# A change to a kernel

A Trainium2 kernel in Tile for eight cores. Each change is traced through the code before it is run; then its result is given, and at the end why.

## The inputs

From the reference program:

~~~python
kernel_name = 'mk_decoder_postln_d1_seqx_r8_25c900'
~~~

The reference program's inputs, by name, type and shape, before any split over the cores:

~~~text
x: bfloat16 [8, 256, 256]
ctx_512: bfloat16 [8, 64, 64]
L0_attn_Wq: bfloat16 [256, 256]
L0_attn_bq: bfloat16 [256]
L0_attn_Wk: bfloat16 [256, 256]
L0_attn_bk: bfloat16 [256]
L0_attn_Wv: bfloat16 [256, 256]
L0_attn_bv: bfloat16 [256]
L0_attn_Wo: bfloat16 [256, 256]
L0_attn_bo: bfloat16 [256]
L0_attn_latent_keys: bfloat16 [64, 256]
L0_xattn_Wq: bfloat16 [2048, 256]
L0_xattn_w_kc_q: bfloat16 [16, 128, 192]
L0_xattn_w_kc_kv: bfloat16 [16, 128, 64]
L0_xattn_W_qr: bfloat16 [16, 192, 64]
L0_xattn_W_kr: bfloat16 [16, 64, 64]
L0_xattn_Wo: bfloat16 [256, 2048]
L0_ffn_w1: bfloat16 [1024, 256]
L0_ffn_g1: bfloat16 [256]
L0_ffn_w2: bfloat16 [1024, 256]
L0_ffn_g2: bfloat16 [256]
L0_ffn_w3: bfloat16 [256, 1024]
L0_ffn_g3: bfloat16 [1024]
~~~

## The kernel

This version passes the check below.

~~~python
import math
import numpy as np
import concourse.bass as bass
import concourse.tile as tile
from concourse import mybir
BF = mybir.dt.bfloat16
F32 = mybir.dt.float32
A = mybir.AluOpType
AF = mybir.ActivationFunctionType
X = mybir.AxisListType.X
ALL = ("core_a", "core_b", "hbm")
FP16 = mybir.dt.float16
OFF = 1536.0
ATH = 0.5 * math.log(3.0)
ORDER = """
*6 Q Q Q Q S0 W S0 W S1 S0 W S0 W K C S0 S0 *3 W S1 S0 S1 S0 S0 *3 L S1 S1 *2 L S1 A0 L A0 S1 L S1 S1 L A0 L A1 A0 A1
*4 K A0 F A1 F K K A1 K K A1 F F
X0 X0 X0 X0 K K X0 K K X1 X0 X1 X0 X1 X1 X0 X1 F X1 X0 X1 X0 *4 X1 X1 silu
H0 X1 *3 H0 *3 H0 H1 H0 H1 H0 H1 H0 H1 H0 H1 H1 H1
"""
def input_shard_spec():
    return {
        "x": (ALL, None, None),
        "ctx_512": (ALL, None, None),
        "L0_xattn_Wq": (ALL, None),
        "L0_xattn_w_kc_q": (ALL, None, None),
        "L0_xattn_w_kc_kv": (ALL, None, None),
        "L0_xattn_W_qr": (ALL, None, None),
        "L0_xattn_W_kr": (ALL, None, None),
        "L0_xattn_Wo": (None, ALL),
        "L0_ffn_w1": (ALL, None),
        "L0_ffn_w2": (ALL, None),
        "L0_ffn_w3": (None, ALL),
    }
def _consts():
    p = np.arange(128)
    ident = np.eye(128)
    bdm = 0.25 * (p[:, None] // 16 == np.arange(8)[None, :])
    hh = p // 64
    h16 = np.arange(16)[None, :]
    same = p[:, None] % 16 == h16
    selx = -1.0 * (same & (p[:, None] < 32))
    selt = -0.5 * (same & (p[:, None] >= 32) & (p[:, None] < 64))
    seln = -1.0 * (same & ((p[:, None] < 16) | ((p[:, None] >= 32) & (p[:, None] < 48))))
    sd = np.stack([(h16 == (2 * j + hh)[:, None]) for j in range(8)], 1).reshape(128, 128)
    return np.concatenate([ident, bdm, selx, selt, seln, sd], 1).astype(np.float32)
def _rope():
    inv = 1.0 / 10000.0 ** (np.arange(0, 64, 2, dtype=np.float32) / np.float32(64))
    f = np.arange(64, dtype=np.float32)[:, None] * inv[None, :]
    sin = np.repeat(np.sin(f), 2, axis=-1)
    cos = np.repeat(np.cos(f), 2, axis=-1)
    sin[:, :32] *= -1.0
    return np.concatenate([cos, sin], 1).astype(np.float32)
def kernel(tc, ins, outs):
    nc = tc.nc
    V, S, G, T, SY = nc.vector, nc.scalar, nc.gpsimd, nc.tensor, nc.sync
    import ml_dtypes
    cdat = nc.inline_tensor(_consts().astype(ml_dtypes.bfloat16), name="cst")
    rdat = nc.inline_tensor(_rope(), name="ropet")
    groups = [list(range(8))]
    with (
        tc.sbuf_pool(name="sb", bufs=1) as sb,
        tc.sbuf_pool(name="wk", bufs=2) as wk,
        tc.psum_pool(name="ps", bufs=3) as ps,
    ):
        heat = [0]
        def bank(tag, dt=F32):
            w = 512 if dt == F32 else 1024
            b = ps.tile([128, w], dt, tag="bank_" + tag, name="bank_" + tag, bufs=2 if tag == "w" else 3)
            for _ in range(heat[0]):
                T.matmul(b[:].bitcast(F32), warm[:, 0:128], warm[:], start=True, stop=True)
            heat[0] = 0
            return b
        TG = ("a", "b")
        S.preload_act_table_set("natural_log_exp_and_others")
        def load(eng, name, shape, src, dt=BF):
            t = sb.tile(shape, dt, name=name)
            eng.dma_start(out=t[:], in_=src)
            return t
        cst = load(SY, "cst_sb", [128, 312], cdat[:, :])
        xs = load(S, "xs", [128, 2, 256], ins["x"][0].rearrange("(t p) d -> p t d", p=128))
        wq = load(SY, "wq", [128, 2, 256], ins["L0_attn_Wq"].rearrange("(t p) d -> p t d", p=128))
        lat = load(S, "lat", [64, 256], ins["L0_attn_latent_keys"][:, :])
        bqv = sb.tile([128, 2, 2], BF, name="bqv")
        SY.dma_start(out=bqv[:, 0, :], in_=ins["L0_attn_bq"].rearrange("(t p) -> p t", p=128))
        xwq = load(G, "xwq", [128, 2, 256], ins["L0_xattn_Wq"].rearrange("(h k) d -> k h d", h=2))
        wkq = load(G, "wkq", [128, 2, 192], ins["L0_xattn_w_kc_q"].rearrange("h k q -> k h q"))
        wkr = load(S, "wkr", [64, 2, 64], ins["L0_xattn_W_kr"].rearrange("h c r -> c h r"))
        wqr = load(S, "wqr", [96, 4, 64], ins["L0_xattn_W_qr"].rearrange("h (c q) r -> q (h c) r", c=2))
        xwo = load(SY, "xwo", [128, 2, 256], ins["L0_xattn_Wo"].rearrange("(t p) k -> p t k", p=128))
        wkv = load(G, "wkv", [128, 2, 64], ins["L0_xattn_w_kc_kv"].rearrange("h k c -> k h c"))
        wo = load(SY, "wo", [128, 2, 256], ins["L0_attn_Wo"].rearrange("(t p) d -> p t d", p=128))
        kv = load(SY, "kv", [64, 64], ins["ctx_512"][0])
        rope = load(SY, "rope", [64, 128], rdat[:, :], F32)
        wv = load(SY, "wv", [128, 2, 256], ins["L0_attn_Wv"].rearrange("(t p) d -> p t d", p=128))
        wn = sb.tile([128, 3, 256], BF, name="wn")
        SY.dma_start(out=wn[:, 0, :], in_=ins["L0_ffn_w1"][:, :])
        SY.dma_start(out=wn[:, 1, :], in_=ins["L0_ffn_w2"][:, :])
        SY.dma_start(
            out=wn[:, 2, :].rearrange("p (t h) -> p t h", t=2),
            in_=ins["L0_ffn_w3"].rearrange("(t p) h -> p t h", p=128),
        )
        SY.dma_start(out=bqv[:, 1, :], in_=ins["L0_attn_bv"].rearrange("(t p) -> p t", p=128))
        bo = load(SY, "bo", [128, 256], ins["L0_attn_bo"][:].partition_broadcast(128))
        g12 = sb.tile([128, 2, 256], BF, name="g12")
        SY.dma_start(out=g12[:, 0, :], in_=ins["L0_ffn_g1"][:].partition_broadcast(128))
        SY.dma_start(out=g12[:, 1, :], in_=ins["L0_ffn_g2"][:].partition_broadcast(128))
        g3 = load(SY, "g3", [128, 1024], ins["L0_ffn_g3"][:].partition_broadcast(128))
        ident = cst[:, 0:128]
        bdm = cst[:, 128:136]
        m_x = cst[:, 136:152]
        m_t = cst[:, 152:168]
        m_n = cst[:, 168:184]
        m_sd = cst[:, 184:312].rearrange("p (j h) -> p j h", j=8)
        def const(shape, val, dt=F32, name="k", eng=None):
            t = sb.tile(shape, dt, name=name)
            (eng or G).memset(t[:], val)
            return t
        def bc(ap, n):
            return ap.unsqueeze(2).to_broadcast([ap.shape[0], ap.shape[1], n])
        warm = const([128, 512], 0.0, BF, name="warm", eng=V)
        ones_f = const([128, 128], 1.0, name="ones_f", eng=V)
        asr = const([128, 4], 0.0, name="asr", eng=V)
        eps5 = const([128, 1], 1e-5, name="eps5", eng=V)
        off = const([128, 1], OFF, name="off", eng=V)
        noff = const([128, 1], -OFF, name="noff", eng=V)
        wkrT = const([128, 128], 0.0, BF, name="wkrT", eng=V)
        KB = const([128, 128], 0.0, BF, name="KB", eng=V)
        sts = [const([128, 128], 0.0, BF, name=f"st{i}", eng=V) for i in range(4)]
        lds = [const([128, 128], 0.0, BF, name=f"lds{i}", eng=V) for i in range(2)]
        mhalf = const([128, 1], -0.5, name="mhalf")
        selx = sb.tile([128, 16, 64], BF, name="selx")
        selt = sb.tile([128, 16, 64], BF, name="selt")
        seln = sb.tile([128, 16, 64], BF, name="seln")
        seld = sb.tile([128, 8, 8, 16], BF, name="seld")
        id16 = sb.tile([128, 128], FP16, name="id16")
        gma = sb.tile([128, 8, 512], BF, name="gma")
        asa = sb.tile([1, 8, 4], F32, name="asa")
        twa = sb.tile([128, 8, 768], BF, name="twa")
        oa = sb.tile([128, 2, 8, 256], BF, name="oa")
        def evac(eng, dst, src):
            (eng.copy if eng is S else eng.tensor_copy)(dst, src)
        def tr(dst, src, n=128):
            T.transpose(dst, src, ident[0:n, 0:n])
        def tr4(src, tag, eng, name):
            dst = sb.tile([128, 2, 256], BF, name=name)
            b = bank(tag, BF)
            for t in range(2):
                for c in range(2):
                    tr(b[:, c * 256 + t * 128:c * 256 + t * 128 + 128], src[:, t, c * 128:(c + 1) * 128])
            evac(eng, dst[:].rearrange("p c n -> p (c n)"), b[:, 0:512])
            return dst
        st_ = {}
        BD = sb.tile([128, 2, 8, 64], BF, name="BD")
        bqf = sb.tile([128, 2], F32, name="bqf")
        QT = sb.tile([128, 2, 256], BF, name="QT")
        sT = sb.tile([128, 2, 128], BF, name="sT")
        gm = sb.tile([128, 2, 256], BF, name="gm")
        a1 = sb.tile([96, 4, 256], BF, name="a1")
        a2 = sb.tile([128, 256], BF, name="a2")
        xwoT = sb.tile([128, 2, 256], BF, name="xwoT")
        asum = sb.tile([128, 3], F32, name="asum")
        wT = sb.tile([128, 3, 256], BF, name="wT")
        wvo = sb.tile([128, 2, 256], BF, name="wvo")
        LW = sb.tile([128, 8, 256], BF, name="LW")
        PT = sb.tile([128, 8, 256], BF, name="PT")
        x1h = sb.tile([128, 2, 256], BF, name="x1h")
        x1l = sb.tile([128, 2, 256], BF, name="x1l")
        x1T = sb.tile([128, 2, 256], BF, name="x1T")
        kr = sb.tile([64, 2, 64], BF, name="kr")
        k1 = sb.tile([64, 64], F32, name="k1")
        k2 = sb.tile([64, 64], F32, name="k2")
        GK = sb.tile([128, 2, 1024], BF, name="GK")
        VM = sb.tile([128, 8, 256], BF, name="VM")
        sm = sb.tile([128, 4], F32, name="sm")
        sw = sb.tile([128, 3], F32, name="sw")
        th = sb.tile([128, 3], F32, name="th")
        nth = sb.tile([128, 3], F32, name="nth")
        la = sb.tile([128, 2, 3], F32, name="la")
        alp = sb.tile([128, 3], F32, name="alp")
        tw = sb.tile([128, 3, 256], BF, name="tw")
        x2 = sb.tile([128, 2, 256], F32, name="x2")
        xqT = sb.tile([128, 2, 2, 256], BF, name="xqT")
        xo = sb.tile([128, 2, 256], BF, name="xo")
        def send(i, dst, src):
            recv = cc.sems[i]
            inc = cc.remote_dma_broadcast_einops(dst, src, remote_sem=recv, repeat="R p f -> S p R f")
            cc.wait_inc(recv, inc, acquire=[dst])
        def gen_q():
            st_["xT"] = tr4(xs, "a", V, "xT")
            V.tensor_copy(bqf[:], bqv[:, 0, :])
            yield
            wqT = tr4(wq, "b", S, "wqT")
            yield
            b = bank("w", BF)
            for g in range(2):
                tr(b[:, g * 64:g * 64 + 64], lat[:, g * 128:(g + 1) * 128], 64)
            for g in range(2):
                V.tensor_tensor(
                    BD[:, g], b[:, g * 64:g * 64 + 64].unsqueeze(1).to_broadcast([128, 8, 64]), bc(bdm, 64), A.mult
                )
            yield
            for g in range(2):
                b = bank("a")
                for c in range(2):
                    T.matmul(b[:, 0:256], wqT[:, c, g * 128:(g + 1) * 128], st_["xT"][:, c, :],
                             start=(c == 0), stop=(c == 1))
                if g == 0:
                    S.activation(QT[:, g, :], b[:, 0:256], AF.Identity, bias=bqf[:, g:g + 1])
                else:
                    V.tensor_scalar(QT[:, g, :], b[:, 0:256], bqf[:, g:g + 1], None, A.add)
            yield
        def gen_s(t):
            v8 = wk.tile([128, 16, 8], F32, name="v8")
            bb = []
            for g in range(2):
                b = bank(TG[t])
                bb.append(b)
                T.matmul(b[:], QT[:, g, t * 128:(t + 1) * 128],
                         BD[:, g].rearrange("p h l -> p (h l)"), start=True, stop=True)
            yield
            for g in range(2):
                for u in range(2):
                    for h in range(4 * u, 4 * u + 4):
                        V.max(out=v8[:, g * 8 + h, :], in_=bb[g][:, h * 64:(h + 1) * 64])
                    yield
            d4 = wk.tile([128, 16, 4], F32, name="d4")
            V.tensor_tensor(d4[:], v8[:, :, 0:4], v8[:, :, 0:1].to_broadcast([128, 16, 4]), A.subtract)
            cm = wk.tile([128, 2, 16], F32, name="cm")
            V.tensor_tensor(cm[:, 1, :], v8[:, :, 3], v8[:, :, 4], A.add)
            e4 = wk.tile([128, 16, 4], F32, name="e4")
            S.activation(e4[:], d4[:], AF.Exp)
            yield
            s4 = wk.tile([128, 16], F32, name="s4")
            V.tensor_reduce(s4[:], e4[:], axis=X, op=A.add)
            l4 = wk.tile([128, 16], F32, name="l4")
            S.activation(l4[:], s4[:], AF.Ln)
            yield
            V.tensor_tensor(cm[:, 0, :], v8[:, :, 0], l4[:], A.add)
            st4 = sts[t][:, 0:64].rearrange("p (a b h) -> p a b h", a=2, b=2)
            V.tensor_copy(st4[:, :, 0, :], cm[:])
            V.tensor_tensor(st4[:, :, 1, :], cm[:], st4[:, :, 0, :], A.subtract)
            yield
            b = bank(TG[t], BF)
            tr(b[:, 0:128], sts[t][:])
            S.copy(sT[:, t, :], b[:, 0:128])
            yield
        def gen_w():
            for h in range(2):
                b = bank("w")
                for c in range(2):
                    T.matmul(b[0:96, c * 256:(c + 1) * 256], wkq[:, h, c * 96:(c + 1) * 96], xwq[:, h, :],
                             start=True, stop=True)
                S.copy(a1[:, 2 * h:2 * h + 2, :].rearrange("p c n -> p (c n)"), b[0:96, :])
                yield
            b = bank("b", BF)
            tr(b[:, 0:64], wkr[:].rearrange("c h r -> c (h r)"), 64)
            for h in range(2):
                hs = slice(h * 64, (h + 1) * 64)
                S.copy(wkrT[hs, h * 64:(h + 1) * 64], b[hs, 0:64])
            yield
            b = bank("w", BF)
            for h in range(2):
                for t in range(2):
                    tr(b[:, h * 256 + t * 128:h * 256 + t * 128 + 128], xwo[:, t, h * 128:(h + 1) * 128])
            S.copy(xwoT[:].rearrange("p c n -> p (c n)"), b[:, 0:512])
            yield
            b = bank("w")
            for h in range(2):
                hs = slice(h * 64, (h + 1) * 64)
                for c in range(2):
                    T.matmul(b[hs, 0:256], wqr[:, 2 * h + c, :], a1[:, 2 * h + c, :], start=(c == 0), stop=(c == 1))
            S.copy(a2[:], b[:, 0:256])
            b = bank("w")
            for h in range(2):
                T.matmul(b[h * 64:(h + 1) * 64, 256:512], wkv[:, h, :], xwoT[:, h, :], start=True, stop=True)
            T.matmul(b[:, 0:256], wkrT[:], a2[:], start=True, stop=True)
            S.copy(gm[:].rearrange("p a n -> p (a n)"), b[:])
            send(0, gma[:], gm[:].rearrange("p a n -> p (a n)"))
            yield
        def gen_f():
            V.tensor_reduce(asum[:], wn[:], axis=X, op=A.add, apply_absolute_value=True)
            b = bank("w")
            T.matmul(b[:, 0:3], ones_f[:], asum[:], start=True, stop=True)
            V.tensor_copy(asr[:, 0:3], b[:, 0:3])
            send(1, asa[:], asr[0:1, :])
            yield
            b = bank("w", BF)
            for i in range(2):
                for c in range(2):
                    tr(b[:, (i * 2 + c) * 128:(i * 2 + c + 1) * 128], wn[:, i, c * 128:(c + 1) * 128])
            for c in range(2):
                tr(b[:, (4 + c) * 128:(5 + c) * 128], wn[:, 2, c * 128:(c + 1) * 128])
            V.tensor_copy(wT[:].rearrange("p c n -> p (c n)"), b[:, 0:768])
            yield
            b = bank("w")
            T.matmul(b[:, 0:32], ones_f[0:1, :], asa[:].rearrange("p r f -> p (r f)"), start=True, stop=True)
            V.tensor_reduce(sm[:], b[:, 0:32].rearrange("p (r f) -> p f r", r=8), axis=X, op=A.add)
            G.tensor_scalar(sw[:], sm[:, 0:3], 1.0 / (1024 * 256), None, A.mult)
            G.tensor_scalar(th[:], sw[:], 1e-8, ATH, A.add, A.mult)
            G.tensor_scalar(nth[:], th[:], -1.0, None, A.mult)
            yield
            for i in range(3):
                lt = wk.tile([128, 256], BF, name="lt")
                V.tensor_scalar(lt[:], wT[:, i, :], nth[:, i:i + 1], None, A.is_lt)
                V.scalar_tensor_tensor(tw[:, i, :], wT[:, i, :], th[:, i:i + 1], lt[:], A.is_gt, A.subtract)
            send(2, twa[:], tw[:].rearrange("p a n -> p (a n)"))
            yield
            S.activation(la[:, 0, :], sw[:], AF.Ln, bias=1.0)
            S.activation(la[:, 1, :], sw[:], AF.Ln, bias=1.0, scale=-1.0)
            G.tensor_tensor(alp[:], la[:, 0, :], la[:, 1, :], A.subtract)
            G.tensor_scalar(alp[:], alp[:], 0.5 / 127.0, None, A.mult)
            yield
        def gen_l():
            woT = st_["woT"] = tr4(wo, "w", S, "woT")
            yield
            b = bank("w")
            for c in range(2):
                for i in range(2):
                    T.matmul(b[:, c * 256:(c + 1) * 256], wv[:, i, c * 128:(c + 1) * 128], woT[:, i, :],
                             start=(i == 0), stop=(i == 1))
            S.copy(wvo[:].rearrange("p c n -> p (c n)"), b[:])
            yield
            for jj in range(4):
                b = bank("w")
                for k in range(2):
                    j = jj * 2 + k
                    T.matmul(b[:, k * 256:(k + 1) * 256],
                             BD[:, j // 4, (j % 4) * 2:(j % 4) * 2 + 2, :].rearrange("p h l -> p (h l)"),
                             woT[:, j // 4, :], start=True, stop=True)
                dst = LW[:, jj * 2:jj * 2 + 2, :].rearrange("p j n -> p (j n)")
                if jj % 2:
                    V.tensor_scalar(dst, b[:], 4.0, None, A.mult)
                else:
                    S.mul(dst, b[:], 4.0)
                yield
        def gen_a(t):
            tk = slice(t * 128, (t + 1) * 128)
            y = None
            for q in range(2):
                be = bank(TG[t])
                bt = bank(TG[t])
                for bb, sel in ((be, selx), (bt, selt)):
                    for k in range(4):
                        j = q * 4 + k
                        lh = BD[:, q, 2 * k:2 * k + 2, :].rearrange("p h l -> p (h l)")
                        T.matmul(bb[:, k * 128:(k + 1) * 128], lh, QT[:, q, tk], start=True, stop=False)
                        T.matmul(bb[:, k * 128:(k + 1) * 128],
                                 sel[:, 2 * j:2 * j + 2, :].rearrange("p h l -> p (h l)"),
                                 sT[:, t, :], start=False, stop=True)
                ex = wk.tile([128, 4, 128], BF, name="ex")
                S.activation(ex[:].rearrange("p a b -> p (a b)"), be[:], AF.Exp)
                V.scalar_tensor_tensor(
                    PT[:, q * 4:q * 4 + 4, tk], bt[:].rearrange("p (a b) -> p a b", a=4), 0.0,
                    ex[:], A.is_ge, A.mult)
                yield
            y = bank(TG[t])
            o = y[:, 0:256]
            T.matmul(o, ident, bo[:], start=True, stop=False)
            for i in range(2):
                T.matmul(o, bqv[:, 1, i:i + 1].to_broadcast([128, 128]), st_["woT"][:, i, :], start=False, stop=False)
            T.matmul(o, ident, xs[:, t, :], start=False, stop=False)
            for c in range(2):
                T.matmul(o, st_["xT"][:, c, tk], wvo[:, c, :], start=False, stop=False)
            for j in range(4):
                T.matmul(o, PT[:, j, tk], LW[:, j, :], start=False, stop=False)
            yield
            for j in range(4, 8):
                T.matmul(o, PT[:, j, tk], LW[:, j, :], start=False, stop=(j == 7))
            mv = bn(o)
            ln = wk.tile([128, 1], F32, name="ln")
            S.activation(ln[:], mv[:, 1:2], AF.Ln, bias=eps5[:])
            rs = wk.tile([128, 1], F32, name="rs1")
            S.activation(rs[:], ln[:], AF.Exp, scale=-0.5)
            V.tensor_scalar(x1h[:, t, :], o, mv[:, 0:1], rs[:], A.subtract, A.mult)
            yield
            b = bank(TG[t], BF)
            for c in range(2):
                tr(b[:, c * 128:c * 128 + 128], x1h[:, t, c * 128:(c + 1) * 128])
            S.copy(x1T[:, :, tk], b[:, 0:256].rearrange("p (c n) -> p c n", c=2))
            nm = affine(mv, rs, "nm1")
            xf = wk.tile([128, 256], F32, name="xf")
            S.activation(xf[:], o, AF.Identity, bias=nm[:], scale=rs[:])
            G.tensor_tensor(x1l[:, t, :], xf[:], x1h[:, t, :], A.subtract)
            yield
        def bn(src):
            st6 = wk.tile([128, 6], F32, name="st6")
            V.bn_stats(st6[:], src)
            mv = wk.tile([128, 2], F32, name="mv")
            V.bn_aggr(mv[:], st6[:])
            return mv
        def rsqrt(name, var, mul, add):
            ve = wk.tile([128, 1], F32, name=name + "v")
            G.tensor_scalar(ve[:], var, mul, add, A.mult, A.add)
            rs = wk.tile([128, 1], F32, name=name)
            G.tensor_tensor(rs[:], ve[:], mhalf[:], A.pow)
            return rs
        def affine(mv, rs, name):
            nm = wk.tile([128, 1], F32, name=name)
            G.tensor_scalar(nm[:], mv[:, 0:1], rs[:], -1.0, A.mult, A.mult)
            return nm
        def gen_k():
            G.tensor_tensor(k1[:], kv[:], rope[:, 0:64], A.mult)
            G.tensor_tensor(k2[:, 0:32], kv[:, 32:64], rope[:, 64:96], A.mult)
            G.tensor_tensor(k2[:, 32:64], kv[:, 0:32], rope[:, 96:128], A.mult)
            G.tensor_tensor(kr[:], k1[:].unsqueeze(1).to_broadcast([64, 2, 64]),
                            k2[:].unsqueeze(1).to_broadcast([64, 2, 64]), A.add)
            yield
            b = bank("w", BF)
            tr(b[:, 0:64], kr[:].rearrange("l h c -> l (h c)"), 64)
            for h in range(2):
                hs = slice(h * 64, (h + 1) * 64)
                S.copy(KB[hs, h * 64:(h + 1) * 64], b[hs, 0:64])
            yield
            for q in range(2):
                for c in range(2):
                    b = bank("w")
                    for k in range(4):
                        j = q * 4 + k
                        T.matmul(b[:, k * 128:(k + 1) * 128], gma[:, j, c * 128:(c + 1) * 128], KB[:],
                                 start=True, stop=True)
                    evac(V if c else S, GK[:, c, q * 512:(q + 1) * 512], b[:])
                    yield
            for jj in range(4):
                b = bank("w")
                T.matmul(b[:], KB[:], gma[:, 2 * jj:2 * jj + 2, 256:512], start=True, stop=True)
                S.copy(VM[:, 2 * jj:2 * jj + 2, :].rearrange("p j n -> p (j n)"), b[:])
                yield
        def gen_x(t):
            tk = slice(t * 128, (t + 1) * 128)
            st = sts[2 + t]
            bs = []
            for q in range(2):
                b = bank(TG[t])
                for c in range(2):
                    T.matmul(b[:], x1T[:, c, tk], GK[:, c, q * 512:(q + 1) * 512], start=(c == 0), stop=(c == 1))
                V.tensor_reduce(st[:, q * 8:q * 8 + 8], b[:].rearrange("p (h l) -> p h l", h=8), axis=X, op=A.max)
            yield
            b = bank(TG[t], BF)
            mT = wk.tile([128, 128], BF, name="mT")
            E = wk.tile([128, 8, 128], BF, name="E")
            for q in range(2):
                bs.append(bank(TG[t]))
                for k in range(4):
                    j = q * 4 + k
                    for c in range(2):
                        T.matmul(bs[q][:, k * 128:(k + 1) * 128], GK[:, c, j * 128:(j + 1) * 128], x1T[:, c, tk],
                                 start=(c == 0 and k == 0), stop=False, skip_group_check=True)
                yield
            tr(b[:, 0:128], st[:])
            S.copy(mT[:], b[:, 0:128])
            yield
            for q in range(2):
                for k in range(4):
                    j = q * 4 + k
                    T.matmul(bs[q][:, k * 128:(k + 1) * 128],
                             selx[:, 2 * j:2 * j + 2, :].rearrange("p h l -> p (h l)"), mT[:],
                             start=False, stop=True, skip_group_check=True)
                S.activation(E[:, q * 4:q * 4 + 4, :].rearrange("p a b -> p (a b)"), bs[q][:], AF.Exp)
            yield
            b = bank(TG[t])
            for j in range(8):
                T.matmul(b[:, 0:128], seld[:, j].rearrange("p a h -> p (a h)"), E[:, j, :],
                         start=(j == 0), stop=(j == 7))
            ld = wk.tile([128, 128], F32, name="ld")
            S.activation(ld[:], b[:, 0:128], AF.Ln)
            V.tensor_copy(lds[t][0:64, :], ld[0:64, :])
            V.tensor_tensor(lds[t][32:64, :], ld[32:64, :], lds[t][32:64, :], A.subtract)
            yield
            P2 = wk.tile([128, 8, 128], BF, name="P2")
            for q in range(2):
                for k in range(4):
                    j = q * 4 + k
                    T.matmul(bs[q][:, k * 128:(k + 1) * 128],
                             seln[:, 2 * j:2 * j + 2, :].rearrange("p h l -> p (h l)"), lds[t][:],
                             start=False, stop=True, skip_group_check=True)
                S.activation(P2[:, q * 4:q * 4 + 4, :].rearrange("p a b -> p (a b)"), bs[q][:], AF.Exp)
            yield
            b = bank(TG[t])
            y = b[:, 0:256]
            T.matmul(y, ident, x1h[:, t, :], start=True, stop=False)
            T.matmul(y, ident, x1l[:, t, :], start=False, stop=False)
            for j in range(8):
                T.matmul(y, P2[:, j, :], VM[:, j, :], start=False, stop=(j == 7))
            mv = bn(y)
            rr = rsqrt("rr", mv[:, 1:2], 1.0 + 1e-8, 1e-13)
            xg = wk.tile([128, 2, 256], F32, name="xg")
            for i in range(2):
                V.scalar_tensor_tensor(xg[:, i, :], y, mv[:, 0:1], g12[:, i, :], A.subtract, A.mult)
            mx = wk.tile([128, 2], F32, name="mx")
            V.tensor_reduce(mx[:], xg[:], axis=X, op=A.max, apply_absolute_value=True)
            rs = rsqrt("rs2", mv[:, 1:2], 1.0, 1e-5)
            nm = affine(mv, rs, "nm2")
            yield
            cl = wk.tile([128, 2], F32, name="cl")
            V.tensor_scalar(cl[:], mx[:], rr[:], 1e-4, A.mult, A.max)
            rc = wk.tile([128, 2], F32, name="rc")
            V.reciprocal(rc[:], cl[:])
            cs = wk.tile([128, 2], F32, name="cs")
            V.tensor_scalar(cs[:], rc[:], rr[:], 127.0, A.mult, A.mult)
            dd = wk.tile([128, 2], F32, name="dd")
            G.tensor_tensor(dd[:], cl[:], alp[:, 0:2], A.mult)
            z = wk.tile([128, 2, 256], FP16, name="z")
            zc = wk.tile([128, 2, 256], FP16, name="zc")
            for i in range(2):
                V.tensor_scalar(z[:, i, :], xg[:, i, :], cs[:, i:i + 1], OFF, A.mult, A.add)
            V.tensor_scalar(zc[:], z[:], OFF - 128.0, OFF + 127.0, A.max, A.min)
            S.activation(x2[:, t, :], y, AF.Identity, bias=nm[:], scale=rs[:])
            st_["dd", t] = dd
            yield
            b = bank(TG[t], FP16)
            for i in range(2):
                for c in range(2):
                    T.transpose(b[:, (i * 2 + c) * 128:(i * 2 + c + 1) * 128], zc[:, i, c * 128:(c + 1) * 128], id16[:])
            for i in range(2):
                (V.tensor_scalar(xqT[:, i, :, tk], b[:, i * 256:(i + 1) * 256].rearrange("p (c n) -> p c n", c=2),
                                 -OFF, None, A.add) if i == 0 else
                 S.activation(xqT[:, i, :, tk], b[:, i * 256:(i + 1) * 256].rearrange("p (c n) -> p c n", c=2),
                              AF.Identity, bias=noff[:]))
            yield
        def gen_ff(t):
            tk = slice(t * 128, (t + 1) * 128)
            dd = st_["dd", t]
            h = wk.tile([128, 1024], F32, name="h")
            ss = wk.tile([128, 2], F32, name="ss")
            hg = wk.tile([128, 1024], F32, name="hg")
            mxh = wk.tile([128, 2], F32, name="mxh")
            for q in range(2):
                hs = slice(q * 512, (q + 1) * 512)
                p = (bank(TG[t]), bank("w"))
                for i in range(2):
                    for c in range(2):
                        T.matmul(p[i][:], xqT[:, i, c, tk],
                                 twa[:, q * 4:q * 4 + 4, i * 256 + c * 128:i * 256 + c * 128 + 128],
                                 start=(c == 0), stop=(c == 1))
                a = wk.tile([128, 512], F32, name="a")
                S.activation(a[:], p[0][:], AF.Silu, scale=dd[:, 0:1])
                V.scalar_tensor_tensor(h[:, hs], a[:], dd[:, 1:2], p[1][:], A.mult, A.mult)
                yield
                sq = wk.tile([128, 512], BF, name="sq")
                S.activation(sq[:], h[:, hs], AF.Square, accum_out=ss[:, q:q + 1])
                (V if q else G).tensor_tensor(hg[:, hs], h[:, hs], g3[:, hs], A.mult)
            for q in range(2):
                V.tensor_reduce(mxh[:, q:q + 1], hg[:, q * 512:(q + 1) * 512], axis=X, op=A.max,
                                apply_absolute_value=True)
            mh = wk.tile([128, 1], F32, name="mh")
            V.tensor_tensor(mh[:], mxh[:, 0:1], mxh[:, 1:2], A.max)
            s1 = wk.tile([128, 1], F32, name="s1")
            G.tensor_tensor(s1[:], ss[:, 0:1], ss[:, 1:2], A.add)
            r = rsqrt("r2", s1[:], 1.0 / 1024, 1e-8)
            yield
            cl = wk.tile([128, 1], F32, name="cl2")
            V.tensor_scalar(cl[:], mh[:], r[:], 1e-4, A.mult, A.max)
            rc = wk.tile([128, 1], F32, name="rc2")
            V.reciprocal(rc[:], cl[:])
            cs = wk.tile([128, 1], F32, name="cs2")
            V.tensor_scalar(cs[:], rc[:], r[:], 127.0, A.mult, A.mult)
            d3 = wk.tile([128, 1], F32, name="d3")
            G.tensor_tensor(d3[:], cl[:], alp[:, 2:3], A.mult)
            z = wk.tile([128, 1024], FP16, name="z2")
            zc = wk.tile([128, 1024], FP16, name="zc2")
            S.activation(z[:, 0:512], hg[:, 0:512], AF.Identity, bias=off[:], scale=cs[:])
            V.tensor_scalar(z[:, 512:1024], hg[:, 512:1024], cs[:], OFF, A.mult, A.add)
            for q in (1, 0):
                V.tensor_scalar(zc[:, q * 512:(q + 1) * 512], z[:, q * 512:(q + 1) * 512],
                                OFF - 128.0, OFF + 127.0, A.max, A.min)
            yield
            hqT = wk.tile([128, 8, 128], BF, name="hqT")
            for q in (1, 0):
                b = bank(TG[t], FP16)
                for k in range(4):
                    T.transpose(b[:, k * 128:(k + 1) * 128], zc[:, (q * 4 + k) * 128:(q * 4 + k + 1) * 128], id16[:])
                dst = hqT[:, q * 4:q * 4 + 4, :].rearrange("p a b -> p (a b)")
                if q:
                    V.tensor_scalar(dst, b[:, 0:512], -OFF, None, A.add)
                else:
                    S.activation(dst, b[:, 0:512], AF.Identity, bias=noff[:])
            yield
            b = bank(TG[t])
            o = b[:, 0:256]
            for n, k in enumerate((4, 5, 6, 7, 0, 1, 2, 3)):
                T.matmul(o, hqT[:, k, :], twa[:, k, 512:768], start=(n == 0), stop=(n == 7))
            y = wk.tile([128, 256], F32, name="y")
            V.scalar_tensor_tensor(y[:], o, d3[:], x2[:, t, :], A.mult, A.add)
            mv = bn(y[:])
            rs = rsqrt("rs3", mv[:, 1:2], 1.0, 1e-5)
            yield
            V.tensor_scalar(xo[:, t, :], y[:], mv[:, 0:1], rs[:], A.subtract, A.mult)
            send(3 + t, oa[:, t], xo[:, t, :])
            SY.dma_start(out=ov[t], in_=oa[:, t])
            yield
        ov = outs[0][:, :, :].rearrange("b (t p) d -> t p b d", p=128)
        gens = {}
        mk = {"Q": gen_q, "W": gen_w, "F": gen_f, "L": gen_l, "K": gen_k}
        for t in "01":
            mk["S" + t] = lambda t=int(t): gen_s(t)
            mk["A" + t] = lambda t=int(t): gen_a(t)
            mk["X" + t] = lambda t=int(t): gen_x(t)
            mk["H" + t] = lambda t=int(t): gen_ff(t)
        with tc.collective(
            replica_groups=groups, shared_outs=[gma[:], asa[:], twa[:], oa[:, 0], oa[:, 1]], sems=5
        ) as cc:
            G.tensor_copy(selx[:], bc(m_x, 64))
            G.tensor_copy(selt[:], bc(m_t, 64))
            with tc.manual_schedule(engines={mybir.EngineType.PE, mybir.EngineType.Activation,
                                             mybir.EngineType.DVE, mybir.EngineType.Pool}):
                for tok in ORDER.split():
                    if tok == "C":
                        G.tensor_copy(seln[:], bc(m_n, 64))
                        G.tensor_copy(seld[:], m_sd.unsqueeze(2).to_broadcast([128, 8, 8, 16]))
                        G.tensor_copy(id16[:], ident)
                    elif tok[0] == "*":
                        heat[0] = int(tok[1:])
                    elif tok == "silu":
                        S.preload_act_table_set("silu_and_others")
                    else:
                        if tok not in gens:
                            gens[tok] = mk[tok]()
                        next(gens[tok])
~~~

## The check

Each version is built for the chip and then run in the instruction-level simulator with its race detector on. The run must end, and the outputs must be finite and agree with the reference within bounds. A version can fail by a data race, a semaphore race, a deadlock, NaN or inf, wrong values, a read of memory that it has not written, or a refusal by the build. The simulator fills memory that was never written with NaN and refuses most reads of bytes that still belong to an earlier tile. Tile gives a tile its slot at its first write; tiles of one tag take their slots in the order in which the code first writes them, while other ready work may be reordered; a deadlock over slots is found when the kernel is built.

## Change 1, to the kernel above

~~~diff
--- before.py
+++ after.py
@@ -13,10 +13,10 @@
 OFF = 1536.0
 ATH = 0.5 * math.log(3.0)
 ORDER = """
-*6 Q Q Q Q S0 W S0 W S1 S0 W S0 W K C S0 S0 *3 W S1 S0 S1 S0 S0 *3 L S1 S1 *2 L S1 A0 L A0 S1 L S1 S1 L A0 L A1 A0 A1
-*4 K A0 F A1 F K K A1 K K A1 F F
-X0 X0 X0 X0 K K X0 K K X1 X0 X1 X0 X1 X1 X0 X1 F X1 X0 X1 X0 *4 X1 X1 silu
-H0 X1 *3 H0 *3 H0 H1 H0 H1 H0 H1 H0 H1 H0 H1 H1 H1
+*6 Q Q Q Q S0 W S0 W S1 S0 W S0 W K C K S0 S0 W L S1 S0 W S1 S0 L S0 L S1 S1 S1 L F A0 L S1 A0 S1 L S1 A0 A1 A0 A1 F
+K K A0 A1 K K A1 K K K K A1
+X0 X0 X0 F F X0 X1 X0 X1 X0 X1 X1 X0 X1 F X1 X0 X1 X0 X1 X0 X1 silu
+H0 X1 H0 H0 H1 H0 H1 H0 H1 H0 H1 H0 H1 H1 H1
 """
 def input_shard_spec():
     return {
@@ -271,6 +271,7 @@
                 for c in range(2):
                     T.matmul(b[hs, 0:256], wqr[:, 2 * h + c, :], a1[:, 2 * h + c, :], start=(c == 0), stop=(c == 1))
             S.copy(a2[:], b[:, 0:256])
+            yield
             b = bank("w")
             for h in range(2):
                 T.matmul(b[h * 64:(h + 1) * 64, 256:512], wkv[:, h, :], xwoT[:, h, :], start=True, stop=True)
~~~

### Trace

1. Diff hunks, in order.
   - ORDER is rewritten: `*6` stays and every other `*n` goes. The second `K` moves just after `C`, the `L` and `F` steps move relative to S and A, and `F F` (third and fourth) fall inside X0. Touched: bank tags a (3 slots), b (3), w (2), the `wk` tags (2 slots), and the places of the `send` calls among the steps.
   - gen_w gains a `yield` after `S.copy(a2[:], b[:, 0:256])`. Touched: the number of W steps and tag w.

2. Would a token call `next` on an exhausted generator, or leave work undone? Yields: gen_q 4; gen_s 1+4+1+1+1+1 = 9; gen_w 2+1+1+1(new)+1 = 6; gen_f 5; gen_l 1+1+4 = 6; gen_a 2+1+1+1 = 5; gen_k 1+1+4+4 = 10; gen_x 1+2+7 = 10; gen_ff 2+5 = 7. New tokens: Q 4, S0 9, S1 9, W 6, K 2+8 = 10, L 6, F 2+2+1 = 5, A0 4+1, A1 2+3, X0 10, X1 9+1, H0 7, H1 7. Every count matches, so the send in W6 and both output stores run.

3. Is anything read before its writer in the new text order? First line: S0(9) writes `sT[:,0]` before A0(1), and S1(9) precedes A1(1). L1 to L6 write woT, wvo and LW before A0(3), which reads `LW[:, 0:4]`. C writes seln, seld and id16 ahead of X. K2 transposes kr from K1. KB's off-diagonal blocks hold the memset zeros, and K3 reads KB later.
   W5 writes a2; W6 reads it with wkrT (W3) and xwoT (W4). K3 reads gma after W6's `send(0, ...)`.

4. Second and third lines: K3 to K10 fill GK and VM before X0(1) and X0(8). A0(5) and A1(5) fill x1T and x1l before X0 and X1. Does alp exist for `dd`? The sequence is X0(4) X1(1) X0(5) X1(2) X0(6) X1(3) X1(4) X0(7) X1(5) F5 X1(6) X0(8) X1(7) X0(9). F5 writes alp, and X0(9) reads it afterwards. F3 and F4 precede F5, so sw is present. twa is sent in F4, before H0(1). `st_["dd", 1]` is set by X1(9), before H1(1).

5. Could the slots of a PSUM tag lock up under the fixed engine order?
   - Tag a: S0(1) holds two tiles to S0(5). A0(1) and A0(2) hold two each; y lives from A0(3) to A0(5), where one transpose bank joins. X0(1) comes after A0(5). X0 holds bs[0] and bs[1] from steps 2 and 3 to 7, plus one at a time (mT transpose, then ld): three. X0(8)'s y lasts to X0(9).
   - Tag b: S1(1) holds two when W3 takes the third and finishes with it in its own step. X1 mirrors X0; H1(1) follows X1(10).
   - Tag w: each step's tiles are last read in that step. W5's tile is read by the a2 copy before the new yield, so L1 between W5 and W6 meets no retained tile.
   No tag exceeds its slots.

6. Do `wk` tags with two slots overfill? cm lives from S(6) to S(8), one per t. rs1 and mv of A0 run from A0(4) to A0(5), those of A1 from A1(4) to A1(5). E runs from X(5) to X(6), P2 from X(7) to X(8), and rr, rs2, nm2 from X(8) to X(9): at most one per t. dd spans X(9) to H(2), two in all. The mv of H0(6) is read in H0(7), with H1(4) between, which writes no mv. All fit.

7. Does interleaving damage an accumulation? X0's bs banks stay open while F3 writes a w bank. The Trainium skill's PSUM page says `first_mm` clears bits only in its own 2 KiB bank and quadrants, and these are other banks. The y of A0 is open across A1(1), which writes tag b. Removing `*n` deletes only warming matmuls that a start=True write overwrites.

8. Could the sends cross? Indices 0 (W6), 1 (F1), 2 (F4), 3, 4 keep their order and each has its own `cc.sems[i]`. gma, asa and twa have no earlier accesses, and all cores follow one order with each send before its wait. The engine executing wait_inc is not printed; either way, F3's dependence on peers' F1 is no cycle.

9. Are activation sets mixed? F5's Ln and all Exp steps precede `silu`; X1(10) afterwards uses Identity, as its order against silu did before. The riskiest access is alp in X0(9), closed by F5 standing before it in the third line. The forecast is a pass.

Verdict before the run: it passes the check (chance of passing: 91 in 100).

### Result

The version passed the check.

## Why change 1 passed

A near version read memory that it had not written, or went out of bounds:

~~~text
concourse.bass_interp.WorkerFailure: Worker process crashed during simulation: 3 (exit code 1), 6 (exit code 1)
Worker 3 raised RuntimeError: Attempt to read data for sbuf tensor xqT_214 (id: 78) accessed memory that's uninitialized
(The other workers' errors are in this exception's `raised`, and on stderr.)
~~~

From that version to this one:

~~~diff
--- before.py
+++ after.py
@@ -16,5 +16,5 @@
 *6 Q Q Q Q S0 W S0 W S1 S0 W S0 W K C K S0 S0 W L S1 S0 W S1 S0 L S0 L S1 S1 S1 L F A0 L S1 A0 S1 L S1 A0 A1 A0 A1 F
 K K A0 A1 K K A1 K K K K A1
-X0 X0 X0 F F X0 X1 X0 X1 X0 X1 X1 X0 X1 F X1 X0 X1 X0 X1 X1 silu
+X0 X0 X0 F F X0 X1 X0 X1 X0 X1 X1 X0 X1 F X1 X0 X1 X0 X1 X0 X1 silu
 H0 X1 H0 H0 H1 H0 H1 H0 H1 H0 H1 H0 H1 H1 H1
 """
~~~

`next(gens[tok])` runs one piece of a generator per token, and nothing checks that a generator finishes, so a missing token silently drops the tail of its work. That is where the rewritten ORDER could most easily break. `gen_x` has ten pieces: one for the max, two for the scores, then mT, E, lds, P2, the statistics, z, and last the piece that writes `xqT[:, i, :, tk]`.

In the passing version the third ORDER line holds ten `X0` and nine `X1`; the fourth line adds `X1` right after the first `H0`. So both halves of xqT are written before their readers: `X0` ten before the first `H0`, `X1` ten before the first `H1`.

The near version has only nine `X0`. Its ninth piece still sets `st_["dd", t]`, so `dd = st_["dd", t]` in `gen_ff` raises no error, but no code ever writes token columns 0 to 127 of xqT. The first `H0` then feeds `xqT[:, i, c, tk]` to a matmul. The message names that buffer: `xqT_214`, "accessed memory that's uninitialized". The line that differs adds exactly the missing `X0`. The rule comes from the code; the report comes from the message. Worker 6's own error text is not shown.

The added `yield` in `gen_w` is matched by a sixth `W`, so W's last piece, with `send(0, ...)`, still runs.

On a chip. No chip run of this version is shown, and a pass in the simulator leaves that open.

The trace in hindsight. The forecast was right. Step 2 decided it: it recounted every generator's pieces against its tokens, including `X1` 9+1 and `X0` 10, the last being the count the near version gets wrong. Steps 3 and 4 added the order of writers before readers, though neither names xqT between the tenth `X0` and the first `H0`. The recount of yields, tokens, slot holders and dd lifetimes agrees. Step 7 is loose in one reason: at the old `*3 L` and `*4 K` the next write to the warmed bank is a transpose, with no `start=True` in the code, and at `*4 K` it covers only `b[:, 0:64]`; no other part of that bank is read, so removing the warming matmuls is still harmless. Step 8 left open the unprinted engine of `wait_inc`; by default that call executes nothing and later accesses to the acquired buffer wait, which settles the doubt. The pass also shows that the slots of steps 5 and 6 do not lock up, which the build checks.

To carry over. When a schedule string that steps Python generators is rewritten, count each token against the pieces of its generator, and check that the piece writing a buffer is issued before the token that reads it; a short count need not raise an error in the Python itself.
